# A change to a kernel

A Trainium2 kernel in raw Bass. Each change is traced through the code before it is run; then its result is given, and at the end why.

## The inputs

The reference program's inputs, by name, type and shape:

~~~text
x: float32 [3125, 256]
src: int32 [50000]
dst: int32 [50000]
L0_gnn_weight: float32 [256, 256]
L0_gnn_bias: float32 [256]
L1_gnn_W_conv: float32 [256, 128]
L1_gnn_b_conv: float32 [128]
L1_gnn_W_lin: float32 [128, 64]
L1_gnn_b_lin: float32 [64]
L1_gnn_W_dec1: float32 [64, 128]
L1_gnn_b_dec1: float32 [128]
L1_gnn_W_dec2: float32 [128, 256]
L1_gnn_b_dec2: float32 [256]
L2_gnn_W1: float32 [256, 256]
L2_gnn_b1: float32 [256]
L2_gnn_W2: float32 [256, 256]
L2_gnn_b2: float32 [256]
L2_gnn_a: float32 [1]
L3_gnn_W_gc: float32 [256, 256]
L3_gnn_b_gc: float32 [256]
L3_gnn_W_res: float32 [256, 256]
L3_gnn_b_res: float32 [256]
L3_gnn_Wg: float32 [256, 64]
L3_gnn_bg: float32 [64]
L3_gnn_w1: float32 [64, 256, 512]
L3_gnn_b1: float32 [64, 512]
L3_gnn_w2: float32 [64, 512, 256]
L3_gnn_b2: float32 [64, 256]
L3_gnn_gamma: float32 [256]
L3_gnn_beta: float32 [256]
~~~

## The kernel

This version passes the check below. Parts that the changes do not touch are left out, as marked.

~~~python
from contextlib import ExitStack
import concourse.bass as bass
from concourse import mybir
ALU = mybir.AluOpType
ACT = mybir.ActivationFunctionType
AX = mybir.AxisListType
F32 = mybir.dt.float32
F32R = mybir.dt.float32r
BF16 = mybir.dt.bfloat16
F16 = mybir.dt.float16
I32 = mybir.dt.int32
U32 = mybir.dt.uint32
U8 = mybir.dt.uint8
P = 128
# ... lines 15 to 25 left out
    def tile(self, i):
        assert self.n in (0, self.per_tile), (self.n, self.per_tile)
        self.base, self.n = self.past + i * self.per_tile, 0
    def done(self, ins):
        self.n += 1
        ins.then_inc(self.sem, 1)
        self.eng.wait_ge(self.sem, self.base + self.n)
def gnn_program(nc, A, out):
    x, src, dst = A["x"], A["src"], A["dst"]
    N, F = x.shape
    E = src.shape[0]
    T = (N + P - 1) // P
    NP = T * P
    LAST = N - (T - 1) * P
    EC = (E + P - 1) // P
    EG = (EC + P - 1) // P
    HC = A["L1_gnn_W_conv"].shape[1]
    HL = A["L1_gnn_W_lin"].shape[1]
    NE, _, H = A["L3_gnn_w1"].shape
    HT = H // P
    KF = F // P
    PARTS = 2
# ... lines 48 to 53 stand in the diff
    UNROLL, PAIR = 4, 2
    TURN = 9
    TURNS = -(-T // TURN)
    SPLIT = 5
    CUT = (T + 1) // 2 * P
    ROUND = 3
    TURNED = P + 2
    ROUNDS = -(-T // ROUND)
    MAXCH = TOP * N // P + NE
    MAXCH = -(-MAXCH // RING) * RING
    ZROWS = -(-(MAXCH + RING) // (T - 3))
    NCH = MAXCH + RING
    PART_BITS = 16
    PART = (1 << PART_BITS) // RING + 1
    assert all(n * PART >> PART_BITS == n // RING and n * PART < 1 << 24 for n in range(MAXCH + RING))
    YROWS = -(-TOP * NP // (P * (T - 3)))
    TRASH = NCH * P
    assert FIELDS * FW >= N and FW == 4 * 87 and FW + 1 < BANK and T % 2 == 1 and T % SPLIT == 0 and NCH <= P and F == 256 and HC == P
    a_fwd = nc.dram_tensor("counts_src_on_rows", (T, P, T * P), F32, kind="Internal").ap()
    a_rev = nc.dram_tensor("counts_dst_on_rows", (T, P, T, P), F32, kind="Internal").ap()
    a_fwd2 = nc.dram_tensor("rests_src_on_rows", (T, P, T * P), F32, kind="Internal").ap()
    a_rev2 = nc.dram_tensor("rests_dst_on_rows", (T, P, T, P), F32, kind="Internal").ap()
# ... lines 76 to 78 left out
    with ExitStack() as ctx:
# ... lines 80 to 82 left out
        def S(name):
            if name not in sems:
                sems[name] = ctx.enter_context(nc.semaphore(name))
            return sems[name]
# ... lines 87 to 89 left out
        identF = sb("identF", [P, P])
# ... lines 91 to 96 left out
        wcv = sb("wcv", [P, KF, HC])
        wln = sb("wln", [P, HL])
        wd1 = sb("wd1", [HL, HC])
# ... lines 100 to 107 left out
        col = {k: sb("col_" + k, [P, 1]) for k in ("conv", "lin", "dec1", "a")}
        col_h1 = sb("col_h1", [P, KF])
        wlnT = sb("wlnT", [HL, P])
        wld = sb("wld", [P, HC])
# ... lines 112 to 189 left out
        words = [None, None]
        for n in range(2):
            words[n], at = view(xsb, at, FW + 2, I32)
# ... lines 193 to 277 left out
        psum = ctx.enter_context(nc.psum_tensor("psum", [P, 8, BANK], F32))
# ... lines 279 to 291 left out
            return [hi > t for _, hi in COMBINED].index(True)
        PHASES = ["load", "table"]
        def digit(m):
            return digits[:, m, :].bitcast(U8).rearrange("p (c b) -> p b c", b=4)[:, 0:BYTES, :]
        def fields_of(rows, m):
            return rows[:, 0:FIELDS * FW].rearrange("p (b m c) -> p b m c", m=FIELDS // BYTES, c=FW)[:, :, m, :]
        def of_field(v, n):
            return v[:, n * FW:(n + 1) * FW]
        def turned_tiles(b_par, r):
            s = 2 + 3 * ((TURNS * b_par + r) % 2)
            return s, range(r * TURN, min(T, (r + 1) * TURN))
        def groups_of(e, b):
            v = e.value_load(tab[0:1, bass.ds(b, 1)], min_val=0, max_val=(1 << 30) - 1)
            more = (v >> 9) & 127
            start = e.snap(e.to_reg((v >> 16) * UNROLL), min_val=0, max_val=1 << 15)
            middle = e.snap(e.to_reg(start + (more >> 1) * (2 * UNROLL)), min_val=0, max_val=1 << 15)
            upto = e.snap(e.to_reg(start + more * UNROLL + UNROLL), min_val=0, max_val=1 << 15)
            return e.snap(e.to_reg((v & 511) - start), min_val=-(1 << 15), max_val=511), start, middle, upto
        def next_groups(e, b, start):
            v = e.value_load(tab[0:1, bass.ds(b, 1)], min_val=0, max_val=(1 << 30) - 1)
            more = e.snap(e.to_reg((v >> 7) & 508), min_val=0, max_val=508)
            middle = e.snap(e.to_reg((more & 504) + start), min_val=0, max_val=1 << 15)
# ... lines 314 to 320 stand in the diff
        def heavy_join(e, n):
            e.drain().then_inc(S("heavy_joined"), 1)
            e.wait_ge(S("heavy_joined"), 5 * n)
        SIGNALS = {
            "scaled": ["l0", "h2b"], "part0": ["split", "l0", "l1", "h1a", "h1b", "h2a", "h2b"],
            "summed": ["l0", "l1", "h1a", "h1b", "h2a", "h2b", "l3"],
            "g_turned": ["l0", "l1", "h1b", "l3"], "pre": ["l0", "l1", "l3"], "x_turned": ["l0", "l3"],
            "proj": ["l0", "h1b"], "inner": ["l1", "h1b"], "inner_read": ["l1", "h1b"],
            "normed": ["l0", "l1", "h2b"], "negative": ["l0"], "exped": ["l0"], "active": ["h1b"],
            "x4_made": ["l3"], "x4_turned": ["l3"], "x4T": ["l3"], "logits": ["l3"],
            "x4_kept": ["l3"], "top": ["l3"]}
        SIGNALS["part1"] = SIGNALS["part0"]
        SIGNALS["sum_read"] = SIGNALS["low"] = SIGNALS["summed"]
        SIGNALS["gT"], SIGNALS["xT"] = SIGNALS["g_turned"], SIGNALS["x_turned"]
        SIGNALS["moments"] = SIGNALS["eps"] = SIGNALS["rstd"] = SIGNALS["x_kept"] = SIGNALS["normed"]
        def past(ph, name):
            return T * SIGNALS[name].index(ph)
        def block_of(ph, par):
            return (SIGNALS["summed"].index(ph) + par) % 2
        def block_loads(ph, i, par):
            return 8 * (past(ph, "summed") + i - block_of(ph, par)) + 16
# ... lines 342 to 344 left out
        def nothing(i, par):
            pass
        def tiles(e, body):
            pipeline(e, [(0, body)])
        def pipeline(e, stages, whole=None, unrolled=False):
            depth = max(lag for lag, _ in stages)
            def turn(it, par, known):
                todo = [(lambda f=f, lag=lag: f(it(lag), (par + lag) % 2)) for lag, f in stages
                        if not known or 0 <= it(lag) < T]
                if whole is None:
                    for f in todo:
                        f()
                else:
                    whole(it, par, todo, known)
            pairs = 0 if unrolled else (T - depth) // 2
            for n in range(depth):
                turn(lambda lag, n=n: n - lag, n % 2, True)
            if pairs:
                with e.Fori(0, pairs) as j:
                    for u in range(2):
                        turn(lambda lag, u=u: 2 * j + (depth + u - lag), (depth + u) % 2, False)
            for n in range(depth + 2 * pairs, T + depth):
                turn(lambda lag, n=n: n - lag, n % 2, True)
        def load_biases(e):
# ... lines 369 to 372 left out
            lot += [(bgb[:, :], A["L3_gnn_bg"].rearrange("(a f) -> a f", a=1).to_broadcast([P, NE])),
                    (col["conv"][:, :], A["L1_gnn_b_conv"].rearrange("(p a) -> p a", a=1)),
                    (col["lin"][0:HL, :], A["L1_gnn_b_lin"].rearrange("(p a) -> p a", a=1)),
                    (col["dec1"][:, :], A["L1_gnn_b_dec1"].rearrange("(p a) -> p a", a=1)),
                    (col_h1[:, 0:1], A["L2_gnn_b1"][0:P].rearrange("(p a) -> p a", a=1)),
                    (col_h1[:, 1:2], A["L2_gnn_b1"][P:2 * P].rearrange("(p a) -> p a", a=1)),
                    (col["a"][:, :], A["L2_gnn_a"].rearrange("(p a) -> p a", a=1).to_broadcast([P, 1]))]
# ... lines 380 to 462 left out
        def pe_moe(e):
            for h in range(HT):
                mm = e.transpose(psum[:, 5, h * NE:(h + 1) * NE], b1rows[:, h * P:(h + 1) * P], identF[0:NE, 0:NE])
            mm.then_inc(S("b1_turned"), 1)
            e.wait_ge(S("chunk_experts"), 1)
            e.transpose(psum[0:1, 6, 0:P], ecol[:, 0:1], identF[:, :]).then_inc(S("chunk_experts_up"), 1)
# ... lines 469 to 471 left out
            def turn(j, n):
                e.wait_ge(S(f"rows_in{n}"), 16 * j + 16)
                for k in range(KF):
                    mm = e.transpose(turned[n][:, k * P:(k + 1) * P], xin[n][:, k * P:(k + 1) * P], identF[:, :])
# ... lines 476 to 497 left out
            def chunks(j, ends=False, starts=False):
                for n in range(RING):
# ... lines 500 to 507 left out
                    if n == 0 and starts:
                        e.wait_ge(S("inputs_loaded"), 16 * (LOADS + 2))
                        for a in range(2):
                            mm = e.transpose(pids[a], pick_rows[0:NCH, :, a], identF[0:NCH, 0:NCH])
# ... lines 512 to 526 left out
        def act_moe(e):
            e.wait_ge(S("b1_turned"), 1)
            e.activation(b1T[:, :, :].rearrange("p h x -> p (h x)"), psum[:, 5, 0:HT * NE], ACT.Copy)\
# ... lines 530 to 533 left out
            def gelu(c, n):
                ex = e.value_load(etab[0:1, bass.ds(c, 1)], min_val=0, max_val=NE - 1)
                e.wait_ge(S("hidden_summed"), c + 1)
                for h in range(HT):
                    mm = e.activation(hTs[n][:, h, :], summed[n][:, h * P:(h + 1) * P], ACT.Gelu,
                                      bias=b1T[:, h, bass.ds(ex, 1)])
# ... lines 540 to 556 left out
            for g, (lo, hi) in enumerate(OUT):
                e.wait_ge(S("out_shift"), g + 1)
                for t in range(lo, hi):
                    e.activation(X4[:, t, :], X4[:, t, :], ACT.Identity, scale=out_r[:, t:t + 1], bias=out_shift[:, t:t + 1])\
                        .then_inc(S("out_made"), 1)
        def dve_moe(e, st):
# ... lines 563 to 565 left out
            st.done(e.tensor_scalar(eint[0:1, 0:1], pages[0:1, 0:1], -1.0, float(PART), ALU.add, ALU.mult))
# ... lines 567 to 610 left out
            for g, (lo, hi) in enumerate(COMBINED):
                e.tensor_tensor(X4[:, lo:hi, :], X4[:, lo:hi, :], G[:, :].unsqueeze(1).to_broadcast([P, hi - lo, F]), ALU.subtract)\
# ... lines 613 to 622 left out
            diagonal = identF[:, :].unsqueeze(1).to_broadcast(halves)
# ... lines 624 to 677 left out
        def _(e):
# ... lines 679 to 690 left out
                load(r[k:k + 1, EG - 1, 0:E - full * P], a[full * P:E].rearrange("(c e) -> c e", c=1))
            e.wait_ge(ld, n[0])
            e.sem_inc(S("edges_loaded"), 1)
            e.wait_ge(S("pads_set"), 3)
            phase_end(e, "load")
            load(X[:, 0:T - 1, :], x[0:(T - 1) * P, :].rearrange("(t p) f -> p t f", p=P))
            load(X[0:LAST, T - 1, :], x[(T - 1) * P:N, :])
            for w, k in ((wl0, "L0_gnn_weight"), (wcv, "L1_gnn_W_conv"), (wh1, "L2_gnn_W1"), (wh2, "L2_gnn_W2"),
                         (wgc, "L3_gnn_W_gc"), (wrs, "L3_gnn_W_res"), (wgt, "L3_gnn_Wg")):
                load(w[:, :, :], A[k].rearrange("(k p) f -> p k f", p=P))
            for w, k in ((wln, "L1_gnn_W_lin"), (wd1, "L1_gnn_W_dec1"), (wd2, "L1_gnn_W_dec2")):
                load(w[:, :], A[k])
            load(b1rows[:, :], A["L3_gnn_b1"])
            n[0] += 16 * load_biases(None)
            def zero_rows(buf, c, n):
                e.dma_start(buf[bass.ds(c * P, n * P), :].rearrange("(p k) f -> p k f", p=P),
                            zrow[:, :].bitcast(F32).unsqueeze(1).to_broadcast([P, n, F]))\
                    .then_inc(S("rows_zeroed"), 16)
            phase_end(e, "table")
            e.dma_start(ids[0:NCH * P, :].rearrange("(p c) a -> p (c a)", p=P), G[:, 0:2 * NCH])\
                .then_inc(ld, 16)
# ... lines 712 to 718 stand in the diff
            def store_rows(i, par):
                if isinstance(i, int) and i == T - 2:
                    first_block()
                e.wait_ge(S("lower_cast"), 2 * (i + 1))
                e.wait_ge(S("upper_cast"), i + 1)
                e.dma_start(a_rev[bass.ds(band_of(i, par), 1), :, :, :].rearrange("a p s c -> p (a s c)"),
                            band_rows[par][:, :].bitcast(F32))\
                    .then_inc(S(f"rows_stored_{par}"), 16)
            def store_cols(i, par):
# ... lines 728 to 734 stand in the diff
                    e.wait_ge(S(f"cols_stored_{par}"), 16 * (T // 2 + 1 - par))
            e.wait_ge(S("heavy_known"), 1)
            is_heavy = e.value_load(heavy[0:1, 0:1], min_val=0, max_val=1)
            with e.If(is_heavy > 0):
                counts_stored()
                for h in range(2):
                    e.wait_ge(S(f"block_in0{h}"), 16)
                heavy_join(e, 1)
                with e.Fori(0, T) as b:
                    e.wait_ge(S("rest_turned"), 2 * ROUNDS * (b + 1))
                    band = e.value_load(order[0:1, bass.ds(b, 1)], min_val=0, max_val=T - 1)
                    for n, (rev, fwd) in enumerate(((a_rev, a_fwd), (a_rev2, a_fwd2))):
                        e.dma_start(rev[bass.ds(band, 1), :, :, :].rearrange("a p s c -> p (a s c)"),
                                    band_rows[n][:, :].bitcast(F32))\
                            .then_inc(S("rest_stored"), 16)
                        e.dma_start(fwd[bass.ds(band, 1), :, :].rearrange("a p c -> p (a c)"), band_cols[n][:, :].bitcast(F32))\
                            .then_inc(S("rest_stored"), 16)
                e.wait_ge(S("rest_stored"), 64 * T)
                e.dma_start(blk[0][:, :].bitcast(F32), a_fwd[0:1, :, :].rearrange("a p c -> p (a c)"))\
                    .then_inc(S("block_again"), 16)
                e.wait_ge(S("block_again"), 16)
# ... lines 756 to 801 left out
        def _(e):
# ... lines 803 to 805 left out
            for g in range(EG):
                e.transpose(psum[:, 0, g * P:(g + 1) * P], src_rows[:, g * P:(g + 1) * P], identF[:, :])
                mm = e.transpose(psum[:, 1, g * P:(g + 1) * P], dst_rows[:, g * P:(g + 1) * P], identF[:, :])
            mm.then_inc(S("edges_turned"), 1)
            e.wait_ge(S("chunk_ends"), 2)
            for g in range(EG):
                e.matmul(psum[0:32, 2, g * P:(g + 1) * P], chunk_lo[:, g * 32:(g + 1) * 32], identF[:, :],
                         start=True, stop=True)
                mm = e.matmul(psum[0:32, 3, g * P:(g + 1) * P], chunk_hi[:, g * 32:(g + 1) * 32], identF[:, :],
# ... lines 815 to 817 left out
            for k in range(2):
                mm = e.transpose(psum[0:1, 4, k * 32:(k + 1) * 32], bandcol[0:32, k:k + 1], identF[0:32, 0:32])
# ... lines 820 to 850 left out
                        s, tiles_ = turned_tiles(par, r)
                        for k, t in enumerate(tiles_):
                            o = k % 3 * TURNED
                            mm = e.matmul(psum[:, s + k // 3, o:o + TURNED], band_rows[par][:, t * P:(t + 1) * P],
                                          identR[:, :], start=True, stop=True)
                        mm.then_inc(S("band_transposed"), 1)
                return do
            ends_of = [groups_of(e, 0), None]
            def band(it, par, side, known):
                b = it(0)
                first, middle, last = side if side else (lambda: None,) * 3
                def amid():
                    middle()
                    if b + 1 < T:
                        ends_of[1 - par] = next_groups(e, b + 1, ends_of[par][3])
                first()
                if b < T:
                    chunks(b, par, ends_of[par], amid)
                else:
                    middle()
                last()
# ... lines 872 to 881 stand in the diff
                heavy_join(e, 1)
                with e.Fori(0, T) as b:
                    _, before, _, upto = groups_of(e, b)
                    e.wait_ge(S("rest_turned"), 2 * ROUNDS * b)
                    e.wait_ge(S("rest_degrees"), b)
                    for q in range(NB):
                        w = min(BANK, NP - q * BANK)
                        e.matmul(psum[:, q, 0:w], zrow[:, 0:P], zrow[:, 0:w], start=True, stop=True)
                    with e.Fori(before, upto) as k:
                        e.wait_ge(S("wide_ready"), (FIELDS + 1) * (k + 1))
                        for q in range(NB):
                            w = min(BANK, FIELDS * FW - q * BANK)
                            mm = e.matmul(psum[:, q, 0:w], one_d[:, 0, :], wide_s[:, q * BANK:q * BANK + w],
                                          start=False, stop=True, skip_group_check=True)
                        mm.then_inc(S("wide_used"), 1)
                    e.matmul(psum[:, 7, 0:2 * T], zrow[:, 0:P], zrow[:, 0:2 * T], start=True, stop=True)\
                        .then_inc(S("wide_summed"), 1)
                    e.wait_ge(S("plane1_made"), b + 1)
                    for n in range(2):
                        for r in range(ROUNDS):
                            e.wait_ge(S("rest_turned"), 2 * ROUNDS * b + ROUNDS * n + r)
# ... lines 903 to 941 left out
                        mm.then_inc(S("half_used"), 1)
                    m = k - lo
                    if gap and m % gap == gap - 1 and m // gap < len(side) and k < hi - 1:
                        side[m // gap]()
                if hi == T:
                    if own:
                        mm = e.matmul(o, identR[:, 0:P],
                                      XS[:, bass.ds(i, 1), :, 0:Fw].rearrange("p a s f -> p (a s) f"),
                                      start=False, stop=True, skip_group_check=True)
                    mm.then_inc(S("tile_summed"), 1)
            def sides(spec, it, par):
                return [(lambda f=f, lag=lag: f(it(lag), (par + lag) % 2)) for lag, f in spec[4]
                        if not isinstance(it(0), int) or 0 <= it(lag) < T]
            def last_known(spec):
                return T - READY[spec[0]]
            def sums(specs):
                for q, spec in enumerate(specs):
                    ph = spec[0]
                    depth = max([lag for lag, _ in spec[4]] or [0])
                    after = specs[q + 1] if q + 1 < len(specs) else None
                    before = specs[q - 1][0] if q else "split"
# ... lines 963 to 969 stand in the diff
                        full(2)
                    else:
                        add(spec, None, 2, 0, of(1) + of(2))
                    first = max(3, depth)
                    for n in range(3, first):
                        full(n)
                    pairs = 0 if ph == "l3" else (T - first) // 2
                    if pairs:
                        with e.Fori(0, pairs) as j:
                            for u in range(2):
                                par = (first + u) % 2
                                add(spec, None, 2 * j + (first + u), par,
                                    sides(spec, lambda lag, u=u: 2 * j + (first + u - lag), par))
                    for n in range(first + 2 * pairs, T):
                        full(n)
                    if after is None:
                        for n in range(T, T + depth):
                            for f in of(n):
                                f()
                        continue
                    known = last_known(spec)
                    fill = [(i, k) for i in range(2) for k in range(known)]
                    cut_at = [len(fill) * u // (depth + 1) for u in range(depth + 2)]
                    for u in range(depth + 1):
# ... lines 994 to 1004 left out
            def turn(ph, need, sig, o, a, nt):
                def step(i, par):
                    e.wait_ge(S("tile_" + need), past(ph, need) + i + 1)
                    v = a[par] if isinstance(a, list) else a
                    for k in range(nt):
                        mm = e.transpose(o[:, k * P:(k + 1) * P], v[:, k * P:(k + 1) * P], identF[:, :])
# ... lines 1011 to 1036 left out
            def own_turned(i, par):
                e.wait_ge(S("tile_x_kept"), past("h2b", "x_kept") + i + 1)
                for k in range(KF):
                    mm = e.transpose(pT2[:, k * P:(k + 1) * P],
                                     X[:, i, k * P:(k + 1) * P], identF[:, :])
# ... lines 1042 to 1049 left out
            sums([("l0", XSa, F, False, [
# ... lines 1051 to 1053 left out
                (3, dense("l0", ["xT"], "proj", [o[:, 0:HC] for o in pD2], two(tT2, wcv)))]),
                  ("l1", XSb, HC, True, [
                (2, dense("l1", ["inner_read"], "pre", pD[0], [(tT[:, 1, :], wd2[:, :])])),
                (1, turn("l1", "sum_read", "g_turned", pT, G, 1)),
                (1, dense("l1", ["gT"], "inner", pdec, [(wld[:, :], tT[:, 0, :])]))]),
# ... lines 1059 to 1074 left out
        def _(e):
# ... lines 1076 to 1079 left out
            def read_words(b, par):
# ... lines 1081 to 1084 left out
                e.activation(words[par][:, 0:FW + 1], psum[:, par, 0:FW + 1], ACT.Copy)\
                    .then_inc(S("words_read"), 1)
            def out_rounds(lo, hi):
                def do(b, par):
                    if lo == 0:
                        e.wait_ge(S(f"cols_stored_{par}"), 8 * (b - par))
                    for r in range(lo, hi):
                        e.wait_ge(S("band_transposed"), TURNS * b + r + 1)
                        s, tiles_ = turned_tiles(par, r)
                        full = len(tiles_) // 3
                        for at, banks, n in ((0, full, 3), (full, 1, len(tiles_) % 3)):
                            if n == 0:
                                continue
                            turned = psum[:, s + at:s + at + banks, 0:n * TURNED].rearrange("p g (t c) -> p g t c", c=TURNED)
                            t0 = r * TURN + 3 * at
                            e.activation(outdeg_by[:, bass.ds(b, 1), t0:t0 + n * banks]
                                         .rearrange("p a (g t) -> p (a g) t", t=n), turned[:, :, :, P], ACT.Copy)
                            last = e.activation(band_cols[par][:, t0 * P:(t0 + n * banks) * P]
                                                .rearrange("p (g t c) -> p g t c", t=n, c=P), turned[:, :, :, 0:P], ACT.Copy)
                        last.then_inc(S("band_turned"), 1)
                return do
            def cast_upper(b, par):
                if not (isinstance(b, int) and b < 2):
                    e.wait_ge(S("band_transposed"), TURNS * (b - 1))
                e.wait_ge(S(f"rows_stored_{par}"), 8 * (b - par))
# ... lines 1110 to 1122 stand in the diff
                heavy_join(e, 1)
                with e.Fori(0, T) as b:
                    e.wait_ge(S("rest_stored"), 64 * b)
                    e.wait_ge(S("wide_summed"), b + 1)
                    e.activation(band_rows[0][:, :], psf[:, 0:NP], ACT.Copy).then_inc(S("plane0_made"), 1)
                    for n in range(2):
                        for r in range(ROUNDS):
                            w = min(T, (r + 1) * ROUND) - r * ROUND
                            e.wait_ge(S("rest_transposed"), 2 * ROUNDS * b + ROUNDS * n + r + 1)
                            e.activation(band_cols[n][:, r * ROUND * P:(r * ROUND + w) * P]
                                         .rearrange("p (t c) -> p t c", c=P),
                                         psum[:, 0, 0:w * TURNED].rearrange("p (t c) -> p t c", c=TURNED)[:, :, 0:P],
                                         ACT.Copy).then_inc(S("rest_turned"), 1)
                    e.activation(outdeg_by[:, bass.ds(b, 1), :].rearrange("p a t -> p (a t)"),
                                 psum[:, 7, 0:2 * T].rearrange("p (t two) -> p t two", two=2)[:, :, 0],
                                 ACT.Copy).then_inc(S("rest_degrees"), 1)
                heavy_join(e, 2)
                heavy_join(e, 3)
            def pick(v, par):
                return v[par] if isinstance(v, list) else v
            def split_a(ph, need, a, XS, w):
                def do(i, par):
                    e.wait_ge(S("tile_" + need), past(ph, need) + i + 1)
                    e.activation(XS[:, bass.ds(i, 1), 0, 0:w].rearrange("p a f -> p (a f)"), pick(a, par), ACT.Copy)\
                        .then_inc(S("tile_part0"), 1)
                return do
            def low(ph, w, scale):
                def do(i, par):
                    e.wait_ge(S("tile_summed"), past(ph, "summed") + i + 1)
                    e.wait_ge(S("tile_sum_read"), past(ph, "sum_read") + i)
                    e.activation(Lo[:, 0:w], agg[block_of(ph, par)][:, w:2 * w], ACT.Copy, scale=scale[:, bass.ds(i, 1)])\
                        .then_inc(S("tile_low"), 1)
                return 1, do
            def copy(ph, need, sig, o, a, func=ACT.Copy, **kw):
                def do(i, par):
                    e.wait_ge(S("tile_" + need), past(ph, need) + i + 1)
                    e.activation(o, pick(a, par), func, **kw).then_inc(S("tile_" + sig), 1)
                return do
            def run(ph, stages):
                pipeline(e, stages, unrolled=True)
            def flat(t):
                return t[:, :, :].rearrange("p k c -> p (k c)")
            for t in range(T):
                if t % SPLIT == 0:
# ... lines 1167 to 1175 stand in the diff
                       (4, split_a("l0", "scaled", V2[:, 0:HC], XSb, HC))])
            run("l1", [low("l1", HC, dis),
                       (1, copy("l1", "g_turned", "gT", tT[:, 0, :], pT[:, 0:P], ACT.Relu, bias=col["conv"][:, :])),
                       (1, copy("l1", "inner", "inner_read", tT[:, 1, :], pdec, ACT.Relu, bias=col["dec1"][:, :])),
                       (2, split_a("l1", "normed", Xn, XSa, F))])
            run("h1a", [low("h1a", F, binv), (1, split_a("h1a", "sum_read", G[:, :], XSb, F))])
            def biased(i, par):
                e.wait_ge(S("tile_inner"), past("h1b", "inner") + i + 1)
                for h in range(KF):
                    mm = e.activation(V[:, h * P:(h + 1) * P], pT2[:, h * P:(h + 1) * P], ACT.Identity, bias=col_h1[:, h:h + 1])
                mm.then_inc(S("tile_inner_read"), 1)
            run("h1b", [low("h1b", F, dinv), (2, split_a("h1b", "proj", pD2, XSa, F)),
                        (1, copy("h1b", "g_turned", "gT", flat(tT), pT)), (1, biased)])
            run("h2a", [low("h2a", F, binv), (1, split_a("h2a", "sum_read", G[:, :], XSb, F))])
            run("h2b", [low("h2b", F, dinv), (2, split_a("h2b", "scaled", G2[:, :], XSa, F))])
            def gap_exp(i, par):
                e.wait_ge(S("picks_made"), i + 1)
                if i:
                    e.wait_ge(S("gates_made"), 3 * i)
                e.activation(exps[:, 0:1], top_val[:, i, 0:1], ACT.Exp, scale=-1.0, bias=top_val[:, i, 1:2])\
                    .then_inc(S("gap_exped"), 1)
            run("l3", [low("l3", F, ndst), (2, gap_exp), (1, copy("l3", "x_turned", "xT", flat(tT2), pT2)),
                       (1, copy("l3", "g_turned", "gT", flat(tT), pT)),
                       (1, copy("l3", "x4_turned", "x4T", flat(tT3), px4))])
            act_moe(e)
        @block.vector
        def _(e):
            st = Steps(e, S("dve_setup"))
            e.memset(zrow[:, :].bitcast(U32), 0).then_inc(S("pads_set"), 1)
            st.done(e.memset(src_rows_i, FAR))
            st.done(e.memset(dst_rows_i, FAR))
            e.sem_inc(S("pads_set"), 1)
            st.done(e.memset(X[:, T - 1, :], 0.0))
            e.sem_inc(S("pads_set"), 1)
            e.memset(mhalf[:, :], -0.5)
            e.memset(ones[:, :], 1.0)
            e.memset(onesB[:, :], 1.0)
            e.memset(identR[:, P:P + 1].bitcast(F32), 1.0)
            e.memset(identR[:, P + 1:TURNED].bitcast(F32), 0.0)
            for n in range(2):
                e.memset(band_rows[n][:, FIELDS * FW:NP].bitcast(F32), 0.0)
# ... lines 1217 to 1227 stand in the diff
            e.wait_ge(S("edges_loaded"), 1)
            e.tensor_copy(src_rows, src_rows_i).then_inc(S("rows_float"), 1)
            e.tensor_copy(dst_rows, dst_rows_i).then_inc(S("rows_float"), 1)
            e.wait_ge(S("rows_float"), 2)
            phase_end(e, "load")
            ends = scr1[:, 0:2 * EG]
            d3 = dst_rows.rearrange("c (g e) -> c g e", g=EG)
            st.done(e.tensor_reduce(ends[:, 0:EG], d3, AX.X, ALU.min))
            st.done(e.tensor_reduce(ends[:, EG:2 * EG], d3, AX.X, ALU.max))
            e.tensor_copy(chunk_lo.rearrange("p (g b) -> p g b", g=EG),
                          ends[:, 0:EG].unsqueeze(2).to_broadcast([P, EG, 32])).then_inc(S("chunk_ends"), 1)
            e.tensor_copy(chunk_hi.rearrange("p (g b) -> p g b", g=EG),
                          ends[:, EG:2 * EG].unsqueeze(2).to_broadcast([P, EG, 32])).then_inc(S("chunk_ends"), 1)
            e.wait_ge(S("edges_turned"), 1)
            st.done(e.tensor_copy(srccol, psum[:, 0, 0:EG * P]))
            st.done(e.tensor_copy(icol, srccol))
            st.done(e.tensor_scalar(icol, icol, 2, None, ALU.arith_shift_right))
            st.done(e.tensor_scalar(icol, icol, 754.0, None, ALU.mult))
            st.done(e.tensor_scalar(icol, icol, 16, None, ALU.arith_shift_right))
            st.done(e.tensor_copy(fcol, icol))
            st.done(e.scalar_tensor_tensor(scol, fcol, float(-FW), srccol, ALU.mult, ALU.add))
            st.done(e.tensor_scalar(icol, icol, 11.0, None, ALU.mult))
            st.done(e.tensor_scalar(icol, icol, 5, None, ALU.arith_shift_right))
            st.done(e.scalar_tensor_tensor(icol, fcol, 3.0, icol, ALU.mult, ALU.subtract))
# ... lines 1252 to 1254 left out
            st.done(e.tensor_scalar(pairs_d, dcol.unsqueeze(2).to_broadcast([P, EG * P, 2]), float(-(NP // 2)), None, ALU.add))
# ... lines 1256 to 1260 left out
            st.done(e.scalar_tensor_tensor(in_band[B, :], psum[B, 3, :], bandcol[B, 2:3], in_band[B, :],
                                           ALU.is_ge, ALU.mult))
            BIG = float(EG * P)
# ... lines 1264 to 1267 left out
            e.tensor_scalar(bandcol[B, 0:1], bandcol[B, 4:5], BIG, float(EC - 1), ALU.add, ALU.min)\
# ... lines 1269 to 1276 left out
            st.done(e.tensor_tensor(scr1[0:1, 0:32], br[:, 32:64], br[:, 0:32], ALU.subtract))
            groups = words[0][0:1, 0:32]
            st.done(e.tensor_scalar(groups, scr1[0:1, 0:32], float(UNROLL - 1), None, ALU.add))
# ... lines 1280 to 1284 left out
            st.done(e.tensor_tensor(br[:, 32:64], br[:, 64:96], scr1[0:1, 0:32], ALU.subtract))
# ... lines 1286 to 1315 left out
            def wide(b, k, chunk, by):
                for u in range(by):
                    c = chunk(u)
                    e.wait_ge(S("wide_used"), k + u)
                    e.tensor_scalar(one_d[:, 0, :], nodes[:, bass.ds(b * P, P)], float(NP // 2), dcol[:, bass.ds(c, 1)],
                                    ALU.add, ALU.is_equal).then_inc(S("wide_ready"), 1)
                    for n in range(FIELDS):
                        e.tensor_scalar(of_field(wide_s, n), iota_f, float(n * FW), srccol[:, bass.ds(c, 1)],
# ... lines 1324 to 1327 left out
            def cut(b, par):
# ... lines 1329 to 1332 left out
                for m, mask in enumerate(MASKS):
                    e.tensor_scalar(digits[:, m, :], words[par][:, 0:FW], mask, 3 * m, ALU.bitwise_and,
# ... lines 1335 to 1340 left out
            pipeline(e, [(0, first_half), (1, cut), (0, next_ends), (0, second_half), (2, nothing)], unrolled=True)
# ... lines 1342 to 1365 left out
            with e.If(is_heavy > 0):
                heavy_join(e, 1)
                with e.Fori(0, T) as b:
                    chunk_loop(e.value_load(order[0:1, bass.ds(b, 1)], min_val=0, max_val=T - 1), wide, groups_of(e, b), 1, 3, UNROLL)
                    e.wait_ge(S("plane0_made"), b + 1)
                    e.tensor_tensor(band_rows[1][:, :], psum[:, :, :].rearrange("p b c -> p (b c)")[:, 0:NP],
                                    band_rows[0][:, :].bitcast(F32), ALU.subtract).then_inc(S("plane1_made"), 1)
# ... lines 1373 to 1378 left out
            st.done(e.scalar_tensor_tensor(dinv[:, :], outdeg[:, :], 0.5, dinv[:, :], ALU.is_ge, ALU.mult))
            st.done(e.scalar_tensor_tensor(binv[:, :], indeg[:, :], 0.5, binv[:, :], ALU.is_ge, ALU.mult))
# ... lines 1381 to 1384 left out
            def split_v(ph, a, XS, w, i):
                e.wait_ge(S("tile_part0"), past(ph, "part0") + i + 1)
                e.tensor_tensor(XS[:, bass.ds(i, 1), 1, 0:w].rearrange("p a f -> p (a f)"), a,
                                XS[:, bass.ds(i, 1), 0, 0:w].rearrange("p a f -> p (a f)").bitcast(F32),
                                ALU.subtract).then_inc(S("tile_part1"), 1)
# ... lines 1390 to 1401 left out
            def norm(ph, i, a, o):
# ... lines 1403 to 1405 left out
                e.tensor_scalar(o, a, mv[:, 0:1], rstd[:, 0:1], ALU.subtract, ALU.mult)\
                    .then_inc(S("tile_normed"), 1)
                e.wait_ge(S("tile_normed"), past(ph, "normed") + i + 1)
            def prelu(st, o, a, tmp):
                st.done(e.tensor_scalar(tmp, a, 0.0, col["a"][:, 0:1], ALU.min, ALU.mult))
                return e.scalar_tensor_tensor(o, a, 0.0, tmp, ALU.max, ALU.add)
            for t in range(T):
# ... lines 1413 to 1415 left out
                e.scalar_tensor_tensor(XSa[:, t, 1, :], X[:, t, :], nsrc[:, t:t + 1], XSa[:, t, 0, :].bitcast(F32),
                                       ALU.mult, ALU.subtract).then_inc(S("tile_part1"), 1)
            e.wait_ge(S("norms_ready"), T // SPLIT + 2)
            def run(ph, stages):
                pipeline(e, stages, unrolled=True)
# ... lines 1421 to 1432 left out
            def l0_split(i, par):
                e.wait_ge(S("tile_proj"), past("l0", "proj") + i + 1)
                e.wait_ge(S("tile_part1"), past("l0", "part1") + i)
                e.tensor_scalar(V2[:, 0:HC], pD2[par][:, 0:HC], tcol(dis, i), None, ALU.mult)\
                    .then_inc(S("tile_scaled"), 1)
                e.wait_ge(S("tile_scaled"), past("l0", "scaled") + i + 1)
                split_v("l0", V2[:, 0:HC], XSb, HC, i)
            run("l0", [(1, l0_sum), (2, l0_norm), (4, l0_split)])
            st1 = Steps(e, S("tile_steps"), 3, 4 * T)
            def l1_sum(i, par):
                read_sum("l1", i, par, HC, dis)
# ... lines 1444 to 1496 left out
            e.memset(rooms[:, 0, :], float(P))
            e.memset(rooms[:, 1, :], float(CAP))
            e.memset(pages, float(NE))
            e.memset(page_rows, float(P))
            st.done(e.tensor_scalar(ends_at, iota_e[:, :], float(P), float(P), ALU.mult, ALU.add))
            st.done(e.tensor_scalar(page_expert, iota_e[:, :], pcol[:, 0:1], None, ALU.is_equal))
            st.done(e.tensor_scalar(page_end, pcol[:, 0:1], float(P), float(P), ALU.mult, ALU.add))
# ... lines 1504 to 1539 left out
            def l3_slots(i, par):
# ... lines 1541 to 1547 left out
                st5.done(e.tensor_tensor(past_room, rank.unsqueeze(1).to_broadcast(pair), rooms, ALU.is_ge))
                e.tensor_tensor(rows_of, rank, room, ALU.subtract).then_inc(S("ranks_read"), 1)
                st5.done(e.tensor_tensor(new, taken, room, ALU.is_gt))
                st5.done(e.tensor_tensor_scan(so_far, ones[:, 0:NE], new, 0.0, ALU.mult, ALU.add))
                st5.done(e.tensor_scalar(new_end, so_far, pages[:, 0:1], float(P), ALU.add, ALU.mult))
                st5.done(e.tensor_tensor(further, new_end, ends_at, ALU.subtract))
                st5.done(e.scalar_tensor_tensor(past_room[:, 0, :], further, float(-P), past_room[:, 0, :], ALU.add, ALU.mult))
# ... lines 1555 to 1567 left out
            pipeline(e, [(2, l3_top), (1, l3_sum), (2, l3_slots), (1, l3_x4)], unrolled=True)
            dve_moe(e, st)
        @block.gpsimd
        def _(e):
            e.memset(identF[:, :], 0.0).then_inc(S("ident_set"), 1)
            e.wait_ge(S("ident_set"), 1)
            e.affine_select(out=identF[:, :], in_=identF[:, :], compare_op=ALU.not_equal, fill=1.0, base=0,
# ... lines 1575 to 1592 left out
            e.affine_select(out=vmask[:, :], in_=vmask[:, :], compare_op=ALU.is_ge, fill=0.0, base=LAST - 1,
                            pattern=[[0, P]], channel_multiplier=-1).then_inc(S("masks_set"), 1)
            e.affine_select(out=valid[:, :], in_=valid[:, :], compare_op=ALU.is_ge, fill=0.0, base=N - 1,
# ... lines 1596 to 1603 left out
            e.iota(rows_free[:, :, 0], [[1, P]], base=TOP * NP, channel_multiplier=NCH,
                   allow_small_or_imprecise_dtypes=True).then_inc(S("masks_set"), 1)
            e.memset(rows_free[:, :, 1], 0.0).then_inc(S("masks_set"), 1)
            e.memset(minus[:, :], -1.0).then_inc(S("masks_set"), 1)
            e.iota(pcol[:, :], [[0, 1]], base=0, channel_multiplier=1, allow_small_or_imprecise_dtypes=True)\
                .then_inc(S("masks_set"), 1)
            e.wait_ge(S("iotas_set"), 5)
            e.wait_ge(S("masks_set"), 13)
            phase_end(e, "load")
            phase_end(e, "table")
            e.sem_inc(S("onehots_used"), UNROLL)
            e.sem_inc(S("band_turned"), 1)
            def cast(b, par):
                e.wait_ge(S("words_read"), b + 1)
                carry_wait(e)
                e.tensor_copy(indeg[:, bass.ds(band_of(b, par), 1)], words[par][:, FW:FW + 1]).then_inc(S("degree_kept"), 1)
                if not (isinstance(b, int) and b < 2):
                    e.wait_ge(S("band_transposed"), TURNS * (b - 1))
                e.wait_ge(S(f"rows_stored_{par}"), 8 * (b - par))
                carry_wait(e)
                for m in range(2):
# ... lines 1625 to 1631 stand in the diff
                e.tensor_tensor(nsrc[:, b], nsrc[:, b], mhalf[:, b], ALU.pow).then_inc(S("norms_ready"), 1)
            e.wait_ge(S("degrees_read"), 2)
            for n in (ndst, dis):
                e.tensor_tensor(n[:, :], n[:, :], mhalf[:, :], ALU.pow).then_inc(S("norms_ready"), 1)
            e.wait_ge(S("heavy_known"), 1)
            is_heavy = e.value_load(heavy[0:1, 0:1], min_val=0, max_val=1)
            with e.If(is_heavy > 0):
                heavy_join(e, 1)
                heavy_join(e, 2)
                e.wait_ge(S("degrees_again"), 3)
                e.tensor_tensor(nsrc[:, :], nsrc[:, :], mhalf[:, :], ALU.pow).then_inc(S("norms_again"), 1)
                e.wait_ge(S("norms_again"), 1)
                heavy_join(e, 3)
            e.wait_ge(S("norms_ready"), T // SPLIT + 2)
            def norm_tile(ph, lag):
                def body(i, par):
                    e.wait_ge(S("tile_moments"), past(ph, "moments") + i + 1)
                    carry_wait(e)
                    e.tensor_scalar(ve[:, :], mv[:, 1:2], EPS, None, ALU.add).then_inc(S("tile_eps"), 1)
                    e.wait_ge(S("tile_eps"), past(ph, "eps") + i + 1)
                    e.tensor_tensor(rstd[:, :], ve[:, :], mhalf[:, 0:1], ALU.pow).then_inc(S("tile_rstd"), 1)
                    e.wait_ge(S("tile_normed"), past(ph, "normed") + i + 1)
                    e.tensor_copy(X[:, bass.ds(i, 1), :].rearrange("p a f -> p (a f)"), Xn[par])\
                        .then_inc(S("tile_x_kept"), 1)
                pipeline(e, [(lag, body)], unrolled=True)
# ... lines 1657 to 1684 left out
            def l3_pages(i, par):
# ... lines 1686 to 1688 left out
                e.tensor_tensor(rooms, rooms, taken.unsqueeze(1).to_broadcast([P, TOP, NE]), ALU.subtract).then_inc(done, 1)
# ... lines 1690 to 1703 left out
            pipeline(e, [(2, l3_gates), (2, l3_first), (1, l3_keep), (2, l3_scatter), (2, l3_last), (2, l3_ids)], unrolled=True)
# ... lines 1705 to 1724 left out
~~~

## The check

Each version is built for the chip and then run in the instruction-level simulator with its race detector on. The run must end, and the outputs must be finite and agree with the reference within bounds. A version can fail by a data race, a semaphore race, a deadlock, NaN or inf, wrong values, a read of memory that it has not written, or a refusal by the build. The simulator fills memory that was never written with NaN and refuses most reads of bytes that still belong to an earlier tile.

## Change 1, to the kernel above

~~~diff
--- before.py
+++ after.py
@@ -48,6 +48,7 @@
     BANK = 512
     NB = (NP + BANK - 1) // BANK
     TPB = BANK // P
+    SHIFT = T // 2 - 2
     FIELDS, BYTES = 9, 3
     MASKS = (0x070707, 0x383838, 0xC0C0C0)
     FW = 348
@@ -314,7 +315,7 @@
             upto = e.snap(e.to_reg(start + UNROLL + more), min_val=0, max_val=1 << 15)
             return e.snap(e.to_reg((v & 511) - start), min_val=-(1 << 15), max_val=511), start, middle, upto
         def band_of(i, par):
-            return i >> 1 if par == 0 else T - 1 - (i >> 1)
+            return T - 1 - (i >> 1) if par == 0 else ((i >> 1) + SHIFT) % (T // 2)
         def phase_end(e, name):
             e.drain().then_inc(S("phases_ended"), 1)
             e.wait_ge(S("phases_ended"), 5 * (PHASES.index(name) + 1))
@@ -712,7 +713,7 @@
             assert n[0] == 16 * LOADS
             e.wait_ge(ld, 16 * (LOADS + 1))
             def first_block():
-                e.wait_ge(S("cols_stored_0"), 16)
+                e.wait_ge(S("cols_stored_1"), 16 * (T // 2 - SHIFT + 1))
                 for h, (lo, hi) in enumerate(HALVES):
                     e.dma_start(blk[0][:, lo:hi].bitcast(F32), a_fwd[0:1, :, lo:hi].rearrange("a p c -> p (a c)"))\
                         .then_inc(S(f"block_in0{h}"), 16)
@@ -728,7 +729,7 @@
                 e.wait_ge(S("band_turned"), TURNS * (i + 1) + 1)
                 e.dma_start(a_fwd[bass.ds(band_of(i, par), 1), :, :].rearrange("a p c -> p (a c)"), band_cols[par][:, :].bitcast(F32))\
                     .then_inc(S(f"cols_stored_{par}"), 16)
-            pipeline(e, [(1, store_rows), (2, store_cols)])
+            pipeline(e, [(1, store_rows), (2, store_cols)], unrolled=True)
             def counts_stored():
                 for par in range(2):
                     e.wait_ge(S(f"rows_stored_{par}"), 16 * (T // 2 + 1 - par))
@@ -872,10 +873,6 @@
             pipeline(e, [(2, turn_rounds(0, 1)), (2, turn_rounds(1, TURNS)), (2, nothing)], band, unrolled=True)
             e.wait_ge(S("degrees_summed"), 1)
             e.matmul(psum[:, 0, 0:2], ones[:, :], totals[:, :], start=True, stop=True).then_inc(S("edges_summed"), 1)
-            e.transpose(psum[0:HL, 4, 0:P], wln[:, :], identF[:, :]).then_inc(S("dec_turned"), 1)
-            e.wait_ge(S("dec_joined"), 1)
-            e.matmul(psum[:, 4, P:P + HC], wlnT[:, :], wd1[:, :], start=True, stop=True)
-            e.matmul(psum[:, 4, P + HC:P + HC + 1], wd1[:, :], col["lin"][0:HL, :], start=True, stop=True).then_inc(S("dec_turned"), 1)
             e.wait_ge(S("heavy_known"), 1)
             is_heavy = e.value_load(heavy[0:1, 0:1], min_val=0, max_val=1)
             with e.If(is_heavy > 0):
@@ -963,7 +960,12 @@
                     def of(n):
                         return sides(spec, lambda lag: n - lag, n % 2)
                     def full(n):
+                        e.transpose(psum[0:HL, 4, 0:P], wln[:, :], identF[:, :]).then_inc(S("dec_turned"), 1)
                         add(spec, before if n == 0 else None, n, n % 2, of(n))
+                        e.wait_ge(S("dec_joined"), 1)
+                        e.matmul(psum[:, 4, P:P + HC], wlnT[:, :], wd1[:, :], start=True, stop=True)
+                        e.matmul(psum[:, 4, P + HC:P + HC + 1], wd1[:, :], col["lin"][0:HL, :], start=True, stop=True)\
+                            .then_inc(S("dec_turned"), 1)
                     if q == 0:
                         full(0)
                         full(1)
@@ -1110,13 +1112,6 @@
                 e.wait_ge(S("digits_cut"), len(MASKS) * (b + 1))
                 e.activation(fields_of(band_rows[par], 2), digit(2), ACT.Copy).then_inc(S("upper_cast"), 1)
             pipeline(e, [(1, read_words), (2, out_rounds(0, 2)), (1, cast_upper), (2, out_rounds(2, TURNS)), (3, nothing)])
-            e.wait_ge(S("dec_turned"), 1)
-            e.activation(wlnT[:, :], psum[0:HL, 4, 0:P], ACT.Copy).then_inc(S("dec_joined"), 1)
-            e.wait_ge(S("dec_turned"), 2)
-            e.activation(wld[:, :], psum[:, 4, P:P + HC], ACT.Copy).then_inc(S("dec_joined"), 1)
-            e.activation(col["dec1"][:, :], psum[:, 4, P + HC:P + HC + 1], ACT.Identity, bias=col["dec1"][:, :])\
-                .then_inc(S("dec_joined"), 1)
-            e.wait_ge(S("dec_joined"), 3)
             e.wait_ge(S("heavy_known"), 1)
             is_heavy = e.value_load(heavy[0:1, 0:1], min_val=0, max_val=1)
             with e.If(is_heavy > 0):
@@ -1167,9 +1162,16 @@
                     e.wait_ge(S("norms_ready"), t // SPLIT + 1)
                 e.activation(XSa[:, t, 0, :], X[:, t, :], ACT.Copy, scale=nsrc[:, t:t + 1])\
                     .then_inc(S("tile_part0"), 1)
+            e.wait_ge(S("dec_turned"), 1)
+            e.activation(wlnT[:, :], psum[0:HL, 4, 0:P], ACT.Copy).then_inc(S("dec_joined"), 1)
             e.wait_ge(S("norms_ready"), T // SPLIT + 2)
             for par in range(2):
                 e.wait_ge(S(f"rows_stored_{par}"), 16 * (T // 2 + 1 - par))
+            e.wait_ge(S("dec_turned"), 2)
+            e.activation(wld[:, :], psum[:, 4, P:P + HC], ACT.Copy).then_inc(S("dec_joined"), 1)
+            e.activation(col["dec1"][:, :], psum[:, 4, P + HC:P + HC + 1], ACT.Identity, bias=col["dec1"][:, :])\
+                .then_inc(S("dec_joined"), 1)
+            e.wait_ge(S("dec_joined"), 3)
             run("l0", [low("l0", F, ndst), (1, copy("l0", "g_turned", "gT", flat(tT), pT)),
                        (3, copy("l0", "x_turned", "xT", flat(tT2), pT2)),
                        (2, copy("l0", "negative", "exped", G2[:, :], U[:, :], ACT.Exp)),
@@ -1217,11 +1219,14 @@
             e.wait_ge(S("ident_set"), 2)
             st.done(e.tensor_copy(identR[:, 0:P], identF[:, :]))
             e.wait_ge(S("iotas_set"), 5)
-            halves_i, odd_i, back_i = [words[0][0:32, k * 33:(k + 1) * 33] for k in range(3)]
+            halves_i, odd_i, back_i, wrap_i = [words[0][0:32, k * 33:(k + 1) * 33] for k in range(4)]
             st.done(e.tensor_scalar(halves_i, order[:, :], 1, None, ALU.arith_shift_right))
             st.done(e.tensor_scalar(odd_i, order[:, :], 1, None, ALU.bitwise_and))
             st.done(e.tensor_scalar(back_i, halves_i, -2.0, float(T - 1), ALU.mult, ALU.add))
-            st.done(e.tensor_tensor(back_i, back_i, odd_i, ALU.mult))
+            st.done(e.tensor_scalar(wrap_i, halves_i, float(T // 2 - SHIFT), float(-(T // 2)), ALU.is_ge, ALU.mult))
+            st.done(e.tensor_tensor(wrap_i, wrap_i, back_i, ALU.subtract))
+            st.done(e.scalar_tensor_tensor(wrap_i, wrap_i, float(SHIFT), odd_i, ALU.add, ALU.mult))
+            st.done(e.tensor_tensor(back_i, back_i, wrap_i, ALU.add))
             st.done(e.tensor_tensor(order[:, :], back_i, halves_i, ALU.add))
             st.done(e.tensor_scalar(bandcol[0:32, 2:3], order[:, 32:33], float(P), None, ALU.mult))
             st.done(e.tensor_scalar(bandcol[0:32, 3:4], order[:, 32:33], float(P), float(P - 1), ALU.mult, ALU.add))
@@ -1625,7 +1630,7 @@
                     e.wait_ge(S("digits_cut"), len(MASKS) * b + m + 1)
                     carry_wait(e)
                     e.tensor_copy(fields_of(band_rows[par], m), digit(m)).then_inc(S("lower_cast"), 1)
-            pipeline(e, [(1, cast), (3, nothing)])
+            pipeline(e, [(1, cast), (3, nothing)], unrolled=True)
             e.wait_ge(S("degrees_read"), 1)
             for g in range(T // SPLIT):
                 b = slice(g * SPLIT, (g + 1) * SPLIT)
~~~

### Trace

1. Hunks in order.
- SHIFT = T//2-2, a new constant.
- band_of has a new permutation. It indexes a_rev, a_fwd and indeg.
- first_block waits on cols_stored_1 instead of cols_stored_0, then reads a_fwd[0] into blk[0].
- The sync store pipeline becomes unrolled.
- Tensor engine: the decoder fold (transpose of wln, two matmuls, PSUM bank 4, dec_turned/dec_joined) leaves the place before the heavy branch.
- The same four instructions and the wait enter full(n) in sums.
- ScalarE: the reads of bank 4 (wlnT, wld, col dec1) leave the place before the heavy branch and enter around the wait for norms_ready, before run("l0").
- DVE: wrap_i is a fourth view in words[0], with new arithmetic for order.
- GpSimd: the cast pipeline becomes unrolled.

2. Value of T. FIELDS*FW = 3132 >= N, T is odd and T % 5 == 0. T = 25 is consistent with that (N up to 3132) and is used below. T//2 = 12, SHIFT = 10.

3. Is band_of a permutation? par 0: i = 0,2,..,24 gives 24-(i>>1) = 24..12. par 1: i>>1 = 0..11 gives 10,11,0,1,..,9. Together these are 0..24, each once. The `%` would meet a register value inside a loop, and both printed pipelines that call band_of (sync stores, GpSimd cast) are now unrolled, so i is an int there. The ScalarE pipeline stays looped, but its printed stages index with b, not band_of.

4. Does the DVE order row agree? For b=0: halves 0, odd 0, back 24, wrap multiplied to 0, order 24. For b=1: h=0, back 24, wrap = 0-24, +10 = -14, times 1, back = 10, order 10. For b=3: h=1, back 22, wrap -22+10 = -12, back 10, order 11. For b=5: h=2, is_ge 2.0 true, wrap -12-20 = -32, +10 = -22, back 20-22 = -2, order 0. For b=23: h=11, back 2, wrap -12-2+10 = -4, back -2, order 9. All equal band_of. The values are small, hence exact in the fp32 ALU. wrap_i takes columns 99:132 of a view of FW+2 = 350. Its first access is a write, and each op waits through st.done. Column 32 of order goes through the same formula, so the partition side follows too. Nothing wrong in this part.

5. Does first_block read a_fwd[0] after it lands? Band 0 is i=5, the third store of parity 1. The wait is 16*(12-10+1) = 48. A DMA semaphore shared by several DMAs in flight could reach 48 early, as the Trainium skill on DMA warns. Before filling band_cols[1] for b=7, ScalarE waits `cols_stored_{par}` >= 8*(7-1) = 48, and the i=7 store waits band_turned after that fill. So no fourth store can contribute to the first 48, and 48 means three landed stores. first_block runs at i = 23, when stores 1,3,5 have long been issued, so the wait cannot block.

6. GpSimd and sync unrolled: the waits use ints. cast keeps its `b < 2` exemption and 8*(b-par) is 0,0,16,16. The totals of lower_cast and rows_stored are unchanged. carry_wait is left out.

7. Who frees the waits of the moved fold? ScalarE issues part0 for all 25 tiles, which need norms_ready only, then waits dec_turned >= 1. The tensor engine reaches full(0) and issues the transpose at once, dec_turned = 1. ScalarE copies wlnT, dec_joined = 1. add for tile 0 needs parts and blocks, which do not depend on ScalarE's dec reads. After add, the wait dec_joined >= 1 passes, then the matmuls, dec_turned = 2. ScalarE passes norms_ready and rows_stored, then dec_turned >= 2. No cycle shows in the printed lines.

8. How often does full(n) run? `if q == 0: full(0); full(1)`, then the printed `full(2)` in one branch, and the loops over range(3, first) and range(first + 2*pairs, T). Every call repeats the fold, in l0 and in l3. The fold used to run once, so each repetition needs its own ordering against ScalarE. The only wait is `e.wait_ge(S("dec_joined"), 1)`, met for good after the first copy.

9. Hand run of the join between full(0) and full(1). End of full(0): matmul to psum[:, 4, P:P+HC], then matmul to column P+HC with dec_turned = 2. Next on the same queue is full(1): `e.transpose(psum[0:HL, 4, 0:P], wln[:, :], identF[:, :])`, with no wait between. Meanwhile ScalarE, past dec_turned >= 2, runs `e.activation(wld[:, :], psum[:, 4, P:P + HC], ...)` and then reads column P+HC. Does anything make the transpose wait for these reads? They signal dec_joined 2 and 3, and no tensor line waits for more than 1. They may also start later still, as ScalarE waits for norms_ready and rows_stored first. So a tensor write and a ScalarE read meet in bank 4, on partitions 0:HL of the same quadrants. The columns differ (0:P against P:P+HC+1), but the Trainium skill on PSUM says that disjoint columns of one bank and quadrant still collide and raise PSUM_COLLISION.

10. Are the full(1) matmuls into P:P+HC also unordered? add(…, 1, …) carries of(1), a lag-1 side for tile 0 that probably waits on sum_read, which may depend on tile_low, issued by ScalarE after `dec_joined >= 3`. If so, the same-byte overwrite is ordered by that chain. The body of add's start and the l0 sides are left out, so that overlap stays open. The transpose comes before add and gains nothing from it, so step 9 stands.

11. Later repetitions: full(n) writes bank 4 in l3 too. The maps of pD, pT, pT2 and agg over banks are left out, so a clash with a phase's own tiles cannot be settled. The first clash does not need it. dec_turned climbs beyond 2, but all its increments come from one engine in order and the waits are for 1 and 2, so that semaphore alone gives no ambiguous wait.

12. Other access of the fold: the bank 4 transpose in full(0) comes after the wait for degrees_summed, as in the old place. The order of band turning readers is thus kept. wlnT is written before the matmul reads it, by dec_joined >= 1.

13. Weighing. The permutation, its table, the first-block wait and the unrolling hold up. The repeated fold in full(n) leaves full(1)'s transpose into bank 4 unordered against ScalarE's reads of the same bank, on every schedule as far as ordering goes. Wrong values would be a lesser and later effect, and a hang is not seen. The forecast is a data race, as a PSUM bank conflict in bank 4 near the start of l0.

Verdict before the run: it fails with a data race (chance of passing: 4 in 100).

### Result

The version failed with a data race.

~~~text
PsumBankConflict: PSUM bank conflict (core 0): Activation READ(psum) and the earlier PE WRITE(psum) both use PSUM bank 4, partitions 0-31, and nothing orders them: the earlier instruction is PE instruction #1651 and engine Activation is only synchronized with PE instructions through #1650.
Prior Instruction I-5330 :  PE Matmult out=[dt.float32@psum_set+2048:[[4096, 64], [1, 128]]] in=[dt.float32@identF_set:[[128, 128], [1, 128]], dt.float32@wln_set:[[64, 128], [1, 64]]] start_tensor_calc=True stop_tensor_calc=True is_transpose=True tile_size=(128, 64) tile_position=(0, 0)  update:S[dec_turned]++1
Current Instruction I-10279 : ACT Activation wait:S[dec_turned]>=2 out=[dt.float32@wld_set:[[128, 128], [1, 128]]] in=[dt.float32@psum_set+2176:[[4096, 128], [1, 128]], 0, 1, 0] func=ActivationFunctionType.Copy  update:S[dec_joined]++1
~~~

## Trying a fix

Step 9 found this fault: PE #1651 (I-5330) is full(1)'s repeated `wln` transpose into bank 4. The `wld` activation I-10279 waits `dec_turned` >= 2, which covers PE only through #1650, full(0)'s last fold matmul. The fold must run once, around full(0).

~~~diff
--- before.py
+++ after.py
@@ -961,12 +961,12 @@
                         return sides(spec, lambda lag: n - lag, n % 2)
                     def full(n):
+                        add(spec, before if n == 0 else None, n, n % 2, of(n))
+                    if q == 0:
                         e.transpose(psum[0:HL, 4, 0:P], wln[:, :], identF[:, :]).then_inc(S("dec_turned"), 1)
-                        add(spec, before if n == 0 else None, n, n % 2, of(n))
+                        full(0)
                         e.wait_ge(S("dec_joined"), 1)
                         e.matmul(psum[:, 4, P:P + HC], wlnT[:, :], wd1[:, :], start=True, stop=True)
                         e.matmul(psum[:, 4, P + HC:P + HC + 1], wd1[:, :], col["lin"][0:HL, :], start=True, stop=True)\
                             .then_inc(S("dec_turned"), 1)
-                    if q == 0:
-                        full(0)
                         full(1)
                         full(2)
~~~

The fold runs once: `dec_turned` ends at 2 and no second transpose meets the ScalarE reads. The matmuls still follow the `wlnT` copy through `dec_joined` >= 1, and `run("l0")` still follows `dec_joined` >= 3. The remaining risk is full(1): if its left-out sums or sides use bank 4 before those reads, a second conflict shows. The side for tile 0 likely depends on `tile_low`, so a pass is the likelier result. Chance of passing: 85 in 100.

The patched version passed the check.

The pass confirms that running the fold once, around `full(0)`, closes the reported conflict, and no second fault showed; it was not run on a chip. The patch cures the fault: the repeated bank 4 writes are gone, and the fold stays inside `sums`, with no wait added. It gives up only the repetition. The forecast's remark on the tile 0 side and `tile_low` guesses at left-out lines.

## Why change 1 failed

The Trainium skill's PSUM page gives the rule: two engines must be kept apart by bank and quadrant, not by address. Before the change the fold ran once, outside `full`, so no later transpose of it followed the reads.

On a chip (not run) nothing orders the pair. By the PSUM page, an overlap in time raises `PSUM_COLLISION`, and the read may return wrong data.

The trace in hindsight. The forecast before the first run was right, and step 9 decided it. Recounted, one detail is false: step 1 speaks of "the same four instructions and the wait", but the fold moved into `full(n)` is three tensor instructions (one transpose, two matmuls) and the wait. Nothing later rests on that count. The wait of 48, the ScalarE guard at b=7 and the order values 24, 10, 11, 0 and 9 agree with `band_of`.

Step 10 rested on a guess about `of(1)` and `sum_read`, step 11 on unseen bank maps, and step 12 on who raises `degrees_summed`. Steps 10 and 11 stay open for the failing version. The patched version has no repeated fold, so those overlaps do not arise there. Its pass supports steps 3 to 7 in the simulator only.

To carry over. When straight-line PSUM work moves into a helper that is called several times, check that each later call's first write is ordered, directly or through a chain of waits, after the other engine's accesses to the same bank and quadrant. A `wait_ge` on a fixed semaphore value stays met once it has been reached, if nothing clears or lowers the semaphore, so it does not order a later call after accesses that are signalled beyond that value.
